# A change to a kernel

A Trainium2 kernel in raw Bass. Each change is traced through the code before it is run; then its result is given, and at the end why.

## The inputs

The reference program's inputs, by name, type and shape:

~~~text
x: float32 [1250, 1024]
src: int32 [20000]
dst: int32 [20000]
L0_gnn_W: float32 [1024, 1024]
L0_gnn_a: float32 [1, 2048]
L0_ffn_clip_x: float32 [1]
L0_ffn_clip_down: float32 [1]
L0_ffn_w_gate: float32 [352, 1024]
L0_ffn_w_up: float32 [352, 1024]
L0_ffn_w_down: float32 [1024, 352]
L1_gnn_W1: float32 [1024, 512]
L1_gnn_b1: float32 [512]
L1_gnn_Wg: float32 [4, 1024, 1]
L1_gnn_bg: float32 [4, 1]
L1_ffn_gate_w: float32 [16, 1024]
L1_ffn_w1: float32 [16, 1024, 512]
L1_ffn_w2: float32 [16, 512, 1024]
~~~

## The kernel

This version passes the check below. Parts that the changes do not touch are left out, as marked.

~~~python
from contextlib import ExitStack
import concourse.bass as bass
from concourse import mybir
ALU = mybir.AluOpType
ACT = mybir.ActivationFunctionType
AX_X = mybir.AxisListType.X
AX_XY = mybir.AxisListType.XY
F32 = mybir.dt.float32
F16 = mybir.dt.float16
BF16 = mybir.dt.bfloat16
I16 = mybir.dt.int16
I32 = mybir.dt.int32
U32 = mybir.dt.uint32
RMAX = bass.bass_isa.ReduceOp.absmax
P = 128
EPS = 1e-5
MAGIC = 1.5 * 2.0 ** 23
X_SCALE, W_SCALE = 2.0 ** 8, 2.0 ** 10
G_SCALE = 2.0 ** 6
A_SCALE = 2.0 ** 11
NO_NODE = 4096.0
QMAX = 127.0
class Steps:
    def __init__(self, eng, sem):
        self.eng, self.sem, self.base, self.n = eng, sem, 0, 0
# ... lines 26 to 33 left out
    def enter(self, item, per, items=1):
        self.start, self.per, self.items = self.base + self.n, per, items
        self.base, self.n = item * per + self.start, 0
    def leave(self, total):
        assert self.n == self.per * self.items, (self.n, self.per, self.items)
        self.base, self.n = self.start + total * self.per, 0
CREDIT = 2
def done(i):
    return i + (1 + CREDIT)
def freed(i):
    return i + 1
# ... lines 45 to 47 left out
def pairs(eng, n):
    return eng.Fori(0, n - 1, 2)
def gnn_moe_kernel(nc, x, src, dst, L0_gnn_W, L0_gnn_a, L0_ffn_clip_x, L0_ffn_clip_down, L0_ffn_w_gate,
                   L0_ffn_w_up, L0_ffn_w_down, L1_gnn_W1, L1_gnn_b1, L1_gnn_Wg, L1_gnn_bg,
                   L1_ffn_gate_w, L1_ffn_w1, L1_ffn_w2, out, x_rows):
    N, D = x.shape
    E = src.shape[0]
    NT = -(-N // P)
    NP = NT * P
    LAST = N - (NT - 1) * P
    KD = D // P
# ... lines 59 to 61 left out
    FF = L0_ffn_w_gate.shape[0]
    FC = -(-FF // P)
    H1 = L1_gnn_W1.shape[1]
    K1 = L1_gnn_Wg.shape[0]
    NE = L1_ffn_gate_w.shape[0]
    CAP = int(1.25 * N / NE)
# ... lines 68 to 70 left out
    with ctx:
        def sb(name, shape, dt):
            return ctx.enter_context(nc.sbuf_tensor(name, shape, dt))
        def sem(name):
            return ctx.enter_context(nc.semaphore(name))
# ... lines 76 to 78 left out
        BD = sb("BD", [P, 2 * NP], F32)
        PS = ctx.enter_context(nc.psum_tensor("PS", [P, 8, 512], F32))
        def part(at, size, dt=F32):
            a = arena[:, at:at + size]
            return a if dt is F32 else a.bitcast(dt)
        HB0 = 0
        CC0 = NT * D + 256
        CT0 = CC0 + NT * NP // 2
        GW0 = CT0 + NT * NP // 2
        C = part(CC0, NT * NP // 2, I16).rearrange("p (t n) -> p t n", t=NT)
# ... lines 89 to 93 left out
        W_lo = part(GW0 + KD * D // 2, KD * D // 2, F16).rearrange("p (k n) -> p k n", k=KD)
        junk = part(GW0 + KD * D, D)
        xn_stage = STG[:, 0:2 * D].rearrange("p (b d) -> p b d", b=2)
        xnT_stage = STG[:, 2 * D:4 * D].rearrange("p (b k n) -> p b k n", b=2, k=KD)
        ln_x = STG[:, D:2 * D]
        x_parts = STG[:, 2 * D:3 * D].bitcast(F16).rearrange("p (s d) -> p s d", s=2)
        xT_parts = STG[:, 3 * D:4 * D].bitcast(F16).rearrange("p (s k n) -> p s k n", s=2, k=KD)
        a_row = BD[:, 0:2 * D].rearrange("p (s d) -> p s d", s=2)
        alb = BD[:, 0:NP]
        diag = BD[:, NP:2 * NP]
        AT = STG[:, 0:2 * NP].rearrange("p (b t n) -> p b t n", b=2, t=NT)
        S = STG[:, 2 * NP:3 * NP].rearrange("p (t n) -> p t n", t=NT)
        FFP = FC * P
        wguT = part(GW0, KD * 2 * FFP // 2, BF16).rearrange("p (k s f) -> p k s f", k=KD, s=2)
        wdT = part(GW0 + 3072, FC * D // 2, BF16).rearrange("p (c d) -> p c d", c=FC)
        w_raw = part(GW0 + 4608, 2 * D).rearrange("p (b d) -> p b d", b=2)
        w_q = part(GW0 + 6656, D, BF16).rearrange("p (b d) -> p b d", b=2)
        tmp_m = part(GW0 + 7680, D)
        tmp_p = BD[:, NP:NP + D]
        gu_tmp = w_raw[:, :, 0:320]
        xqT = part(HB0, KD * NP // 2, BF16).rearrange("p (k n) -> p k n", k=KD)
        xq_stage = STG[:, 2 * D:3 * D].bitcast(BF16).rearrange("p (b d) -> p b d", b=2)
        hT = part(HB0 + 5120, FC * NP).rearrange("p (c n) -> p c n", c=FC)
        hq = part(HB0, FC * NP // 2, BF16).rearrange("p (c n) -> p c n", c=FC)
        W1_raw = part(CT0, KD * H1).rearrange("p (k n) -> p k n", k=KD)
        W1_hi = STG[:, 0:KD * H1 // 2].bitcast(F16).rearrange("p (k n) -> p k n", k=KD)
        W1_lo = STG[:, KD * H1 // 2:KD * H1].bitcast(F16).rearrange("p (k n) -> p k n", k=KD)
        G = part(HB0, NT * H1).rearrange("p (t h) -> p t h", t=NT)
        L0 = HB0 + NT * H1
        ln2 = part(L0, D)
        parts2 = part(L0 + D, 2 * D, F16).rearrange("p (b s d) -> p b s d", b=2, s=2)
        partsT2 = part(L0 + 3 * D, 2 * D, F16).rearrange("p (b s k n) -> p b s k n", b=2, s=2, k=KD)
        b1_row = part(CT0 + 4096, H1)
        wg_row = part(CT0 + 4608, 2 * H1).rearrange("p (s h) -> p s h", s=2)
        GS = part(CT0 + 5632, 2 * NT * H1, F16).rearrange("p (q s t h) -> p q s t h", q=2, s=2, t=NT)
        gs_raw = part(CT0, H1)
# ... lines 130 to 136 stand in the diff
        xg = Xf[0:CAP, 0:4 * D].rearrange("p (b d) -> p b d", b=4)
        xgn = Xf[0:CAP, 4 * D:6 * D].rearrange("p (b d) -> p b d", b=2)
        xgT = Xf[:, 6 * D:6 * D + 2 * KD * CAP].rearrange("p (b k c) -> p b k c", b=2, k=KD)
        ge = Xf[0:CAP, 8 * D:9 * D].rearrange("p (b f) -> p b f", b=2)
        geT = Xf[:, 9 * D:9 * D + 8 * CAP].rearrange("p (b k c) -> p b k c", b=2, k=4)
        o_stage = BD[0:CAP, 0:2 * D].rearrange("p (b d) -> p b d", b=2)
        gw_raw = BD[0:NE, 0:D]
        gwT = BD[:, D:D + KD * NE].rearrange("p (k e) -> p k e", k=KD)
        NR = 5 * NE
        slot_of = STG[:, 0:NT * CAP].rearrange("p (t c) -> p t c", t=NT)
        facts = STG[:, 2 * D:2 * D + NT * NR].rearrange("p (t q e) -> p t q e", t=NT, q=5)
        def route(i):
            return STG[:, 3 * D + i * NT * NE:3 * D + (i + 1) * NT * NE].rearrange("p (t e) -> p t e", t=NT)
        ident = sb("ident", [P, P], F32)
        tri = sb("tri", [P, P], F32)
        node_id = sb("node_id", [P, NT], F32)
        exp_id = sb("exp_id", [P, NE], F32)
        dis_in = sb("dis_in", [P, NT], F32)
        dis_out = sb("dis_out", [P, NT], F32)
# ... lines 156 to 162 stand in the diff
        valid = sb("valid", [P, NT], F32)
        first = sb("first", [P, NT], F32)
        wt = sb("wt", [P, NT], F32)
        rank1 = sb("rank1", [P, NT], F32)
        slots = sb("slots", [P, 5, NE], F32)
# ... lines 168 to 175 left out
        ones = sb("ones", [P, P], F32)
        zerosb = sb("zerosb", [P, 512], BF16)
        iota_n = sb("iota_n", [P, NP], F16)
        OH = 4
        oh_dst = sb("oh_dst", [P, OH, P], BF16)
        oh_src = sb("oh_src", [P, OH, NP], BF16)
# ... lines 182 to 197 left out
        RSTD = sb("RSTD", [P, NT], F32)
        NMR = sb("NMR", [P, NT], F32)
        AL = sb("AL", [P, 2, NT], F32)
# ... lines 201 to 264 left out
        row_stored = sem("row_stored")
# ... lines 266 to 282 left out
        yT_psum = sem("yT_psum")
# ... lines 284 to 294 left out
        NG, GN = NP // 320, 320
        W_ITEMS = 2 * FC + KD // 2
        assert W_ITEMS == NT
        w1_in = sem("w1_in")
# ... lines 299 to 303 left out
        w1_scaled = sem("w1_scaled")
        w1_hi_ready = sem("w1_hi_ready")
        w1_lo_ready = sem("w1_lo_ready")
        hi2_ready = sem("hi2_ready")
        lo2_ready = sem("lo2_ready")
        parts2_psum = sem("parts2_psum")
        parts2T_ready = sem("parts2T_ready")
        gs_made = sem("gs_made")
        tanh2_ready = sem("tanh2_ready")
        aw_ready = sem("aw_ready")
# ... lines 314 to 319 stand in the diff
        uv_ready = sem("uv_ready")
        sum2_ready = sem("sum2_ready")
        agg2_psum = sem("agg2_psum")
        g_ready = sem("g_ready")
        xl_added = sem("xl_added")
# ... lines 325 to 329 left out
        lg_psum = sem("lg_psum")
# ... lines 331 to 350 left out
        ge_ready = sem("ge_ready")
        geT_psum = sem("geT_psum")
        geT_ready = sem("geT_ready")
        m2_psum = sem("m2_psum")
        o_ready = sem("o_ready")
# ... lines 356 to 361 stand in the diff
        def _(sp):
# ... lines 363 to 369 stand in the diff
                sp.sem_inc(s, 16)
            sp.wait_ge(pad_set, 1)
            for s, e in enumerate((dst, src)):
                full = P * P
                rows = (E - full) // P
                rest = E - full - rows * P
                sp.dma_start(edges_i[:, s, 0, :], e[0:full].rearrange("(t e) -> t e", e=P)).then_inc(edges_in, 16)
                sp.dma_start(edges_i[0:rows, s, 1, :],
                             e[full:full + rows * P].rearrange("(t e) -> t e", e=P)).then_inc(edges_in, 16)
                if rest:
                    sp.dma_start(edges_i[rows:rows + 1, s, 1, 0:rest],
# ... lines 381 to 391 left out
            for i in range(W_ITEMS):
                b = i % 2
                sp.wait_ge(w_rounded, freed(i))
# ... lines 395 to 407 left out
            sp.wait_ge(x_updated, NT + CREDIT)
            sp.dma_start(W1_raw, L1_gnn_W1.rearrange("(k p) n -> p k n", p=P)).then_inc(w1_in, 16)
            sp.dma_start(b1_row, L1_gnn_b1.partition_broadcast(P)).then_inc(b1_in, 16)
            sp.dma_start(bg_row[:], L1_gnn_bg.rearrange("k o -> (k o)").partition_broadcast(P)).then_inc(b1_in, 16)
            for k in range(K1):
                if k:
                    sp.wait_ge(uv_ready, k * NT)
# ... lines 415 to 440 left out
        def _(pool):
# ... lines 442 to 455 left out
            nc.gpsimd.memset(ones[:], 1.0).then_inc(consts, 1)
# ... lines 457 to 466 left out
            nc.gpsimd.tensor_copy(identb[:], ident[:]).then_inc(consts, 1)
            nc.gpsimd.tensor_copy(identh[:], ident[:]).then_inc(consts, 1)
# ... lines 469 to 487 left out
            with pool.Fori(1, NT - 1) as t:
                ps.enter(t - 1, 1)
# ... lines 490 to 492 left out
                ps.leave(NT - 2)
# ... lines 494 to 497 left out
            for i in range(W_ITEMS):
                b = i % 2
                pool.wait_ge(w_scaled, i + 1)
                pool.wait_ge(wT_psum, freed(i))
# ... lines 502 to 506 left out
                for raw, inv, _ in parts:
                    ps(nc.gpsimd.tensor_scalar(raw, raw, inv, MAGIC, ALU.mult, ALU.add))
                ps.wait()
                for raw, _, q in parts:
                    last = nc.gpsimd.tensor_scalar(q, raw, -MAGIC, 1.0, ALU.add, ALU.mult)
# ... lines 512 to 514 left out
                    nc.gpsimd.memset(w_raw[FF % P:P, b, :], 0.0).then_inc(wpad_set, 1)
                    pool.wait_ge(wpad_set, b + 1)
            pool.wait_ge(var_ready, 1)
            rstd()
            for n in range(2):
                pool.wait_ge(max_ready, n + 1)
# ... lines 521 to 528 stand in the diff
                pool.wait_ge(d_scaled, done(t + j))
                xt = X[:, bass.ds(t + j, 1), :].squeeze(1)
                nc.gpsimd.tensor_tensor(xt, xt, w_raw[:, j, :], ALU.add).then_inc(d_added, 1)
            with pairs(pool, NT) as t:
                add_down(t, 0)
                add_down(t, 1)
# ... lines 535 to 538 left out
            def gs_low(k, t, j):
                n = k * NT + j
                pool.wait_ge(gs_made, done(t + n))
                q = k % 2
                nc.gpsimd.tensor_tensor(GS[:, q, 1, bass.ds(t + j, 1), :].squeeze(1), gs_raw,
                                        GS[:, q, 0, bass.ds(t + j, 1), :].squeeze(1), ALU.subtract).then_inc(gs_ready, 1)
            with pool.Fori(0, NT) as t:
                pool.wait_ge(x1_ready, done(t))
                xl = X[:, bass.ds(t, 1), 0:HD].squeeze(1)
                nc.gpsimd.tensor_tensor(xl, xl, G[:, bass.ds(t, 1), :].squeeze(1), ALU.add).then_inc(xl_added, 1)
                gs_low(0, t, 0)
            for k in range(1, K1):
                with pool.Fori(0, NT) as t:
# ... lines 552 to 578 left out
        def _(dve):
# ... lines 580 to 585 left out
            def variances(scale=1.0):
# ... lines 587 to 590 left out
                v.tensor_scalar(var_e[:], MV[:, :, 1], EPS, scale ** -2, ALU.add, ALU.mult).then_inc(var_ready, 1)
# ... lines 592 to 618 left out
            v.tensor_tensor(rng_f[:, 1, :, :], rng_f[:, 1, :, :], cross[:, 0, :, :],
                            ALU.add).then_inc(rng_ready, 1)
# ... lines 621 to 655 left out
            def h_dot(t, s):
                st(v.scalar_tensor_tensor(out=junk, in0=hbuf[:, bass.ds(t, 1), :].squeeze(1),
                                          scalar=1.0, in1=a_row[:, s, :], op0=ALU.mult, op1=ALU.mult,
                                          accum_out=AL[:, s, bass.ds(t, 1)]))
# ... lines 660 to 694 left out
            def row_of(column):
                n = column.shape[1]
                st.wait()
                v.tensor_tensor(diag[:, 0:n * P].rearrange("p (t n) -> p t n", n=P),
                                ident[:].unsqueeze(1).broadcast_to([P, n, P]),
                                column.unsqueeze(2).broadcast_to([P, n, P]), ALU.mult).then_inc(diag_ready, 1)
            def columns_of(i):
                return bass.ds(i * P, P)
            def weights(i, j):
                cols = columns_of(i + j)
                dve.wait_ge(at_ready, i + (j + CREDIT))
                v.tensor_tensor(S, alb[:, cols].unsqueeze(1).broadcast_to([P, NT, P]),
                                AL[:, 1, :].unsqueeze(2).broadcast_to([P, NT, P]), ALU.add).then_inc(sum_ready, 1)
# ... lines 708 to 711 left out
                dve.wait_ge(agg_psum, freed(i + j))
                v.tensor_tensor(AT[:, j, :, :], S, CT[:, :, cols], ALU.mult).then_inc(at_ready, 1)
                dve.wait_ge(at_ready, done(i + j))
                v.tensor_reduce(at_sum[:, j, :], AT[:, j, :, :].rearrange("p t n -> p n t"), AX_X,
                                ALU.add).then_inc(at_summed, 1)
            def aggregate(i, j):
# ... lines 718 to 728 left out
                v.tensor_tensor(xt, xt, tmp_p, ALU.add).then_inc(x_updated, 1)
# ... lines 730 to 734 left out
            def ffn_scales(i, j):
                dve.wait_ge((wraw_in0, wraw_in1)[j], i * 8 + 16)
                if isinstance(i, int) and i >= 2 * FC:
                    w = slice(2 * (i + j - FC), 2 * (i + j - FC) + 2)
                    rows = w_raw[:, j, 0:2 * FF].rearrange("p (r f) -> p r f", r=2)
                else:
                    w = bass.ds(i + j, 1)
                    rows = w_raw[:, j, :]
# ... lines 743 to 750 left out
            dve.wait_ge(row_stored, 1)
# ... lines 752 to 788 left out
            def round_x(t, j):
                dve.wait_ge(y_ready, done(t + j))
                dve.wait_ge(yT_psum, freed(t + j))
                y = xn_stage[:, j, :]
                st.link(v.tensor_scalar(y, y, QMAX, -QMAX - 1, ALU.min, ALU.max))
                v.tensor_scalar(xq_stage[:, j, :], y, MAGIC, -MAGIC, ALU.add, ALU.add).then_inc(yq_ready, 1)
# ... lines 795 to 808 left out
            with pairs(dve, NG) as g:
                st.enter(g, FC, 2)
# ... lines 811 to 813 left out
                st.leave(NG)
            dve.wait_ge(hT_ready, FC * NG + CREDIT)
# ... lines 816 to 819 left out
            row_of(s_down[:])
            st.link(v.tensor_scalar(hT, hT, -QMAX - 1, MAGIC, ALU.max, ALU.add))
            v.tensor_scalar(hq, hT, -MAGIC, None, ALU.add).then_inc(hq_ready, 1)
            def down(t, j):
                dve.wait_ge(d_psum, done(t + j))
                dve.wait_ge(d_added, freed(t + j))
# ... lines 826 to 831 left out
            dve.wait_ge(row_stored, 2)
            down(0, 0)
            with pairs(dve, NT - 2) as t:
                st.enter(t, 2, 2)
                down(t, 1)
                down_stats(t, 0)
                down(t + 2, 0)
                down_stats(t, 1)
                st.leave(NT - 2)
            down(NT - 2, 1)
            down_stats(NT - 2, 0)
# ... lines 843 to 854 stand in the diff
                                ALU.subtract).then_inc(lo2_ready, 1)
            def x1_out(t, j):
                dve.wait_ge(x1_psum, done(t + j))
                rows = G[:, bass.ds(t + j, 1), :].squeeze(1)
# ... lines 859 to 865 stand in the diff
            st(v.tensor_scalar(dis_in[:], dis[:], G_SCALE, None, ALU.mult))
            v.tensor_scalar(dis_out[:], dis[:], 1.0 / G_SCALE, None, ALU.mult).then_inc(dis_scaled, 1)
            lo_part(0, 0)
            lo_part(0, 1)
            with pairs(dve, NT - 2) as t:
                st.enter(t, 1, 2)
                for j in range(2):
# ... lines 873 to 880 stand in the diff
                v.scalar_tensor_tensor(out=s, in0=s, scalar=A_SCALE, in1=C[:, :, columns_of(c + j)], op0=ALU.mult,
                                       op1=ALU.mult).then_inc(aw_ready, 1)
            def weights_low(k, c, j):
                dve.wait_ge(aw_hi_ready, done(c + (k * NT + j)))
                v.scalar_tensor_tensor(out=AP[:, j % 2, 1, :, :], in0=AP[:, j % 2, 0, :, :], scalar=-A_SCALE,
                                       in1=SS[:, j % 2, :, :], op0=ALU.mult, op1=ALU.add).then_inc(aw_lo_ready, 1)
            def gather_edges(k, c, j):
                dve.wait_ge(agg2_psum, done(c + (k * NT + j)))
                rows = G[:, bass.ds(c + j, 1), :].squeeze(1)
                st.link(v.tensor_scalar(agg_row, PS[:, 5 + j, :], 1.0 / A_SCALE, None, ALU.mult))
                st.link(v.tensor_tensor(agg_row, agg_row, PS[:, 3 + j, :], ALU.add))
                v.scalar_tensor_tensor(out=rows, in0=agg_row, scalar=dis_out[:, bass.ds(c + j, 1)], in1=rows,
# ... lines 893 to 915 stand in the diff
                        weights_low(k, c, j + 1)
                        edge_weights(k, c, j + 2)
# ... lines 918 to 925 stand in the diff
                dve.wait_ge(lg_psum, done(t + j))
                v.tensor_copy(LG[:, bass.ds(t + j, 1), :].squeeze(1), PS[:, j, 0:NE]).then_inc(lg_ready, 1)
            dve.wait_ge(gwT_psum, 1)
            v.tensor_copy(gwT, PS[:, 2, 0:KD * NE].rearrange("p (k e) -> p k e", k=KD)).then_inc(gwT_ready, 1)
            def xnT_out(t, j):
                dve.wait_ge(xnT_psum, done(t + j))
                dve.wait_ge(lg_psum, freed(t + j))
# ... lines 933 to 935 left out
            with pairs(dve, NT - 2) as t:
# ... lines 937 to 943 left out
            dve.wait_ge(lg_ready, NT + CREDIT)
# ... lines 945 to 952 left out
            st.link(v.tensor_tensor(mask, mask, ids, ALU.add))
            st.link(v.tensor_reduce(first[:], mask, AX_X, ALU.min))
            st.link(v.tensor_tensor(mask, mask, first[:].unsqueeze(2).broadcast_to(of_experts), ALU.is_equal))
# ... lines 956 to 958 left out
            st.link(v.tensor_reduce(wt[:], diff, AX_X, ALU.add))
# ... lines 960 to 986 left out
            def xgT_out(e, j):
                dve.wait_ge(xgT_psum, done(e + j))
                dve.wait_ge(m1_psum, freed(e + j))
                v.tensor_copy(xgT[:, j % 2, :, :].rearrange("p (a k) c -> p a (k c)", a=2),
                              PS[:, 0:2, 0:4 * CAP]).then_inc(xgT_ready, 1)
            def geT_out(e, j):
                dve.wait_ge(geT_psum, done(e + j))
                dve.wait_ge(m2_psum, freed(e + j))
                v.tensor_copy(geT[:, j % 2, :, :].rearrange("p k c -> p (k c)"), PS[:, 4, 0:4 * CAP]
                              ).then_inc(geT_ready, 1)
            def rows_made(e, j):
# ... lines 998 to 1000 left out
                v.scalar_tensor_tensor(out=o_stage[:, j % 2, :],
# ... lines 1002 to 1004 left out
                                       op0=ALU.mult, op1=ALU.add).then_inc(o_ready, 1)
# ... lines 1006 to 1021 left out
        def _(act):
            a = nc.scalar
            act.wait_ge(consts, CONSTS)
            def ln_out(t):
# ... lines 1026 to 1028 left out
                ln_steps(a.activation(ln_x, X[:, c, :].squeeze(1), ACT.Identity,
                                      scale=RSTD[:, c], bias=NMR[:, c]))
# ... lines 1031 to 1033 left out
            def ct_out(t):
                act.wait_ge(ct_psum, t + 1)
                wait_from(act, ct_stored, t)
                a.activation(ct_stage, PS[:, 0:3, :].rearrange("p a n -> p (a n)")[:, 0:NP],
                             ACT.Identity, accum_out=deg[:, bass.ds(t, 1)]).then_inc(ct_staged, 1)
            def h_out(t):
                act.wait_ge(h_psum, t + 1)
                a.activation(hbuf[:, bass.ds(t, 1), :].squeeze(1), PS[:, 4:6, :].rearrange("p a n -> p (a n)"),
                             ACT.Copy, scale=1.0 / (X_SCALE * W_SCALE)).then_inc(h_ready, 1)
# ... lines 1043 to 1056 left out
            a.activation(W_hi[:, h, :], W_raw[:, h, :], ACT.Copy, scale=W_SCALE).then_inc(w_hi_ready, 1)
# ... lines 1058 to 1076 left out
            def row_out(n, w):
                act.wait_ge(row_psum, n)
                a.copy((alb if n != 2 else tmp_m)[:, 0:w],
                       PS[:, 0:-(-w // 512), :].rearrange("p a n -> p (a n)")[:, 0:w]).then_inc(row_stored, 1)
            def exp_weights(i, j):
                act.wait_ge(sum_ready, i * 2 + (2 * j + 2))
                a.activation(S, S, ACT.Exp, scale=-1.0).then_inc(act_out, 1)
# ... lines 1084 to 1088 left out
            a.activation(sig[:], clips[:], ACT.Tanh, scale=0.5).then_inc(sig_ready, 1)
            def ffn_weights_out(i, j):
                act.wait_ge(wT_psum, done(i + j))
                bank = PS[:, 6 + j, :].bitcast(BF16).rearrange("p (k n) -> p k n", n=P)
                if isinstance(i, int) and i >= 2 * FC:
# ... lines 1094 to 1102 left out
            with pairs(act, 2 * FC) as i:
# ... lines 1104 to 1117 left out
            def y_out(t, j):
                act.wait_ge(yq_ready, freed(t + j))
                a.activation(xn_stage[:, j, :], X[:, bass.ds(t + j, 1), :].squeeze(1), ACT.Identity,
                             scale=qscale[:, bass.ds(t + j, 1)], bias=qbias[:, bass.ds(t + j, 1)]).then_inc(y_ready, 1)
            def yT_out(t, j):
# ... lines 1123 to 1128 stand in the diff
                y_out(t, 1)
                yT_out(t, 0)
                y_out(t + 2, 0)
                yT_out(t, 1)
# ... lines 1133 to 1140 stand in the diff
                for n in range(2 * FC):
                    j = n % 2
                    act.wait_ge(gu_psum, done(g * FC + n))
                    a.activation(gu_tmp[:, j, :], PS[:, 2 * j, 0:GN], ACT.Tanh,
                                 scale=s_half[:, n % FC:n % FC + 1]).then_inc(tanh_ready, 1)
            row_out(2, D)
            def ln_out2(t, j):
                c = bass.ds(t + j, 1)
                act.wait_ge(lo2_ready, t + (j + CREDIT))
                steps(a.activation(ln2, X[:, c, :].squeeze(1), ACT.Identity, scale=RSTD[:, c], bias=NMR[:, c]))
                steps.wait()
                act.wait_ge(parts2_psum, freed(t + j))
                a.copy(parts2[:, j % 2, 0, :], ln2).then_inc(hi2_ready, 1)
            def xT_out2(t, j):
                act.wait_ge(parts2_psum, done(t + j))
                act.wait_ge(x1_psum, freed(t + j))
                b = j % 2
                a.copy(partsT2[:, b].rearrange("p s k n -> p s (k n)"),
                       PS[:, 4 + 2 * b:6 + 2 * b, :].bitcast(F16)).then_inc(parts2T_ready, 1)
            def scaled_rows(t, j, n):
                rows = G[:, bass.ds(t + j, 1), :].squeeze(1)
                by = dis_in[:, bass.ds(t + j, 1)]
                if n == 0:
                    act.wait_ge(x1_ready, done(t + j))
                else:
                    act.wait_ge(g_ready, done(t + (j + (n - 1) * NT)))
                act.wait_ge(gs_ready, t + (j + n * NT + CREDIT))
                steps(a.mul(gs_raw, rows, by))
                steps.wait()
                a.copy(GS[:, n % 2, 0, bass.ds(t + j, 1), :].squeeze(1), gs_raw).then_inc(gs_made, 1)
            steps = ln_steps
# ... lines 1172 to 1194 stand in the diff
                act.wait_ge(aw_ready, done(c + (k * NT + j)))
# ... lines 1196 to 1226 stand in the diff
                             scale=RSTD[:, bass.ds(t + j, 1)], bias=NMR[:, bass.ds(t + j, 1)]).then_inc(xn_ready, 1)
            act.wait_ge(nmr_ready, 3)
            with pairs(act, NT) as t:
                xn_later(t, 0)
                xn_later(t, 1)
            act.wait_ge(soft_in, 1)
            a.activation(route(0), route(0), ACT.Exp).then_inc(soft_out, 1)
            def xgn_out(e, j):
                act.wait_ge(xgT_psum, freed(e + j))
                a.activation(xgn[:, j % 2, :], xg[:, bass.ds((e + j) % 4, 1), :].squeeze(1), ACT.Identity,
                             scale=slots[0:CAP, 3, bass.ds(e + j, 1)],
                             bias=slots[0:CAP, 4, bass.ds(e + j, 1)]).then_inc(xgn_ready, 1)
            def gelu_out(e, j):
                act.wait_ge(m1_psum, done(e + j))
                act.wait_ge(geT_psum, freed(e + j))
# ... lines 1242 to 1248 left out
            with act.Fori(0, NE - 5, 4) as e:
# ... lines 1250 to 1260 left out
        def _(pe):
            t_ = nc.tensor
# ... lines 1263 to 1342 left out
            def row_products(n, w):
                pe.wait_ge(diag_ready, n)
                for g in range(-(-w // 512)):
                    c = min(512, w - 512 * g)
                    last = t_.matmul(PS[:, g, 0:c], ones[:], diag[:, 512 * g:512 * g + c], start=True, stop=True)
                last.then_inc(row_psum, 1)
            def agg_products(i, j):
                pe.wait_ge(at_ready, done(i + j))
                pe.wait_ge(x_updated, freed(i + j))
# ... lines 1352 to 1360 left out
            pe.wait_ge(row_stored, 1)
            def ffn_weight_transposes(i, j):
                pe.wait_ge(w_rounded, done(i + j))
                pe.wait_ge(wT_stored, freed(i + j))
# ... lines 1365 to 1385 left out
            def y_transposes(t, j):
                pe.wait_ge(yq_ready, done(t + j))
                pe.wait_ge(yT_stored, freed(t + j))
# ... lines 1389 to 1391 left out
                last.then_inc(yT_psum, 1)
            pe.wait_ge(x_updated, NT + CREDIT)
# ... lines 1394 to 1396 left out
            pe.wait_ge(yT_stored, NT + CREDIT)
            pe.wait_ge(wT_stored, W_ITEMS + CREDIT)
            with pairs(pe, NG) as g:
                for n in range(2 * FC):
                    i, c, j = n // FC, n % FC, n % 2
                    pe.wait_ge(hT_ready, freed(g * FC + n))
                    for s in range(2):
                        for k in range(KD):
                            last = t_.matmul(PS[:, 2 * j + s, 0:GN], wguT[:, k, s, c * P:(c + 1) * P],
                                             xqT[:, k, bass.ds((g + i) * GN, GN)], start=(k == 0), stop=(k == KD - 1))
                    last.then_inc(gu_psum, 1)
            pe.wait_ge(hT_ready, FC * NG + CREDIT)
            row_products(2, D)
            pe.wait_ge(hq_ready, 1)
            pe.wait_ge(row_stored, 2)
            def down_products(t, j):
                pe.wait_ge(d_scaled, freed(t + j))
                for c in range(FC):
                    n = min(P, FF - c * P)
                    for g in range(2):
                        last = t_.matmul(PS[:, 2 * j + g, :], hq[0:n, c, bass.ds((t + j) * P, P)],
                                         wdT[0:n, c, g * HD:(g + 1) * HD], start=(c == 0), stop=(c == FC - 1))
                last.then_inc(d_psum, 1)
            with pairs(pe, NT) as t:
                down_products(t, 0)
                down_products(t, 1)
            def part_transposes2(t, j):
                pe.wait_ge(lo2_ready, done(t + j))
                pe.wait_ge(parts2T_ready, freed(t + j))
                b = j % 2
                for s in range(2):
                    bank = PS[:, 4 + 2 * b + s, :].bitcast(F16)
                    for k in range(KD):
                        last = t_.transpose(bank[:, k * P:(k + 1) * P], parts2[:, b, s, k * P:(k + 1) * P], identh[:])
                last.then_inc(parts2_psum, 1)
            def x1_products(t, j):
                pe.wait_ge(parts2T_ready, done(t + j))
# ... lines 1434 to 1457 stand in the diff
                    last = t_.matmul(PS[:, 5 + j, :], AP[:, j, 1, t, :], GS[:, q, 0, t, :],
# ... lines 1459 to 1469 stand in the diff
                for k in range(KD):
                    last = t_.transpose(PS[:, 4 + 2 * j + k // 4, (k % 4) * P:(k % 4 + 1) * P],
                                        xn_stage[:, j, k * P:(k + 1) * P], ident[:])
                last.then_inc(xnT_psum, 1)
            pe.wait_ge(gw_in, 16)
            for k in range(KD):
                last = t_.transpose(PS[:, 2, k * NE:(k + 1) * NE], gw_raw[:, k * P:(k + 1) * P], ident[0:NE, 0:NE])
            last.then_inc(gwT_psum, 1)
            def logit_products(t, j):
                pe.wait_ge(xnT_ready, done(t + j))
                pe.wait_ge(lg_ready, freed(t + j))
                for k in range(KD):
                    last = t_.matmul(PS[:, j, 0:NE], xnT_stage[:, j, k, :], gwT[:, k, :],
                                     start=(k == 0), stop=(k == KD - 1))
                last.then_inc(lg_psum, 1)
            pe.wait_ge(gwT_ready, 1)
            pe.wait_ge(g_ready, K1 * NT + CREDIT)
            transposes(0, 0)
            with pairs(pe, NT - 2) as t:
# ... lines 1489 to 1495 left out
            pe.wait_ge(xnT_ready, NT + CREDIT)
            pe.wait_ge(mask_ready, 1)
            chosen = route(1).rearrange("p t e -> p (t e)")
            t_.matmul(PS[:, 3, 0:NT * NE], tri[:], chosen, start=True, stop=True)
            t_.matmul(PS[:, 4, 0:NT * NE], ones[:], chosen, start=True, stop=True).then_inc(rank_psum, 1)
            pe.wait_ge(cast_ready, 1)
            for t in range(NT):
                last = t_.matmul(PS[0:CAP, 5, 0:NR], slot_of[:, t, :], facts[:, t, :, :].rearrange("p q e -> p (q e)"),
# ... lines 1504 to 1506 left out
            def in_transposes(e, j):
                pe.wait_ge(xgn_ready, done(e + j))
                pe.wait_ge(xgT_ready, e + (j + CREDIT))
# ... lines 1510 to 1513 left out
            def into_experts(e, j):
                pe.wait_ge((we1_in0, we1_in1)[j % 2], (e + j) // 2 * 16 + 32)
                pe.wait_ge(xgT_ready, done(e + j))
                pe.wait_ge(ge_ready, freed(e + j))
# ... lines 1518 to 1522 left out
            def out_transposes(e, j):
                pe.wait_ge(ge_ready, done(e + j))
                pe.wait_ge(geT_ready, e + (j + CREDIT))
# ... lines 1526 to 1529 left out
            def out_of_experts(e, j):
                pe.wait_ge((we2_in0, we2_in1)[j % 2], (e + j) // 2 * 16 + 32)
                pe.wait_ge(geT_ready, done(e + j))
                pe.wait_ge(o_ready, e + (j + CREDIT))
# ... lines 1534 to 1574 left out
~~~

## The check

Each version is built for the chip and then run in the instruction-level simulator with its race detector on. The run must end, and the outputs must be finite and agree with the reference within bounds. A version can fail by a data race, a semaphore race, a deadlock, NaN or inf, wrong values, a read of memory that it has not written, or a refusal by the build. The simulator fills memory that was never written with NaN and refuses most reads of bytes that still belong to an earlier tile.

## Change 1, to the kernel above

~~~diff
--- before.py
+++ after.py
@@ -130,7 +130,9 @@
         SS = part(CT0 + H1, 2 * NP).rearrange("p (b t n) -> p b t n", b=2, t=NT)
         AP = STG[:, 0:2 * NP].bitcast(F16).rearrange("p (b s t n) -> p b s t n", b=2, s=2, t=NT)
         agg_row = part(CT0 + H1 + 2 * NP, H1)
-        dot_out = BD[:, NP:NP + H1]
+        dot_out = part(CT0 + 2 * H1 + 2 * NP, H1)
+        u_diag = part(HB0 + NT * D, 2 * P).rearrange("p (b n) -> p b n", b=2)
+        u_row = BD[:].rearrange("p (q n) -> p q n", q=2)
         W1E = arena[:].rearrange("p (b s k f) -> p b s k f", b=4, s=2, f=512)[:, :, 0]
         W2E = arena[:].rearrange("p (b s m) -> p b s m", b=4, s=2)[:, :, 1].rearrange("p b (k d) -> p b k d", k=4)
         Xf = X[:].rearrange("p t d -> p (t d)")
@@ -156,7 +158,6 @@
         dis = sb("dis", [P, NT], F32)
         bg_row = sb("bg_row", [P, K1], F32)
         U = sb("U", [P, NT], F32)
-        UB = sb("UB", [P, NT], F32)
         V = sb("V", [P, 2, NT], F32)
         LG = sb("LG", [P, NT, NE], F32)
         lg_top = sb("lg_top", [P, NT], F32)
@@ -314,6 +315,13 @@
         aw_hi_ready = sem("aw_hi_ready")
         aw_lo_ready = sem("aw_lo_ready")
         at_summed = sem("at_summed")
+        diag2_ready = sem("diag2_ready")
+        u_psum = sem("u_psum")
+        u_stored = sem("u_stored")
+        early_tanh = sem("early_tanh")
+        early_aw = sem("early_aw")
+        early_hi = sem("early_hi")
+        early_lo = sem("early_lo")
         x1_psum = sem("x1_psum")
         x1_ready = sem("x1_ready")
         gs_ready = sem("gs_ready")
@@ -356,6 +364,7 @@
         sent0 = sem("sent0")
         sent1 = sem("sent1")
         CONSTS = 13
+        FT = NT - 2
         CG = -(-NT // 4)
         block = ctx.enter_context(nc.Block())
         @block.sync
@@ -363,7 +372,7 @@
             for s in (oh_free, xn_ready, xnT_psum, xnT_ready,
                       act_out, at_ready, agg_psum, x_updated, w_rounded, wT_psum, wT_stored, y_ready, yq_ready, yT_psum,
                       yT_stored, gu_psum, tanh_ready, hT_ready, d_psum, d_scaled, d_added, x1_psum, x1_ready, hi2_ready, lo2_ready, parts2_psum, parts2T_ready,
-                      gs_ready, gs_made, aw_ready, aw_hi_ready, aw_lo_ready, agg2_psum, g_ready, lg_psum,
+                      gs_ready, gs_made, diag2_ready, u_psum, u_stored, aw_ready, aw_hi_ready, aw_lo_ready, agg2_psum, g_ready, lg_psum,
                       lg_ready, xgn_ready, xgT_psum, xgT_ready, m1_psum, ge_ready, geT_psum, geT_ready, m2_psum, o_ready):
                 sp.sem_inc(s, CREDIT)
             for s in (we1_in0, we1_in1, we2_in0, we2_in1):
@@ -521,8 +530,6 @@
                 nc.gpsimd.partition_all_reduce(top[:, 2 * n + 1:2 * n + 2], top[:, 2 * n:2 * n + 1], P,
                                                RMAX).then_inc(max_all, 1)
                 if n == 0:
-                    pool.wait_ge(w1_in, 16)
-                    nc.gpsimd.tensor_scalar(W1_raw, W1_raw, W_SCALE, None, ALU.mult).then_inc(w1_scaled, 1)
                     pool.wait_ge(w1_hi_ready, 1)
                     nc.gpsimd.tensor_tensor(W1_lo, W1_raw, W1_hi, ALU.subtract).then_inc(w1_lo_ready, 1)
             def add_down(t, j):
@@ -843,12 +850,15 @@
             down_stats(NT - 2, 1)
             variances(X_SCALE)
             means(2)
-            def dots(rows, t, q):
+            def dots(rows, k, t, j):
+                c = bass.ds(t + j, 1)
                 st(v.scalar_tensor_tensor(out=dot_out, in0=rows, scalar=1.0, in1=wg_row[:, 0, :], op0=ALU.mult,
-                                          op1=ALU.mult, accum_out=U[:, bass.ds(t, 1)]))
+                                          op1=ALU.mult, accum_out=U[:, c]))
                 st.wait()
                 v.scalar_tensor_tensor(out=dot_out, in0=rows, scalar=1.0, in1=wg_row[:, 1, :], op0=ALU.mult,
-                                       op1=ALU.mult, accum_out=V[:, q, bass.ds(t, 1)]).then_inc(uv_ready, 1)
+                                       op1=ALU.mult, accum_out=V[:, k % 2, c]).then_inc(uv_ready, 1)
+                dve.wait_ge(u_psum, freed(t + (j + k * NT)))
+                v.tensor_scalar(u_diag[:, j, :], ident[:], U[:, c], None, ALU.mult).then_inc(diag2_ready, 1)
             def lo_part(t, j):
                 dve.wait_ge(hi2_ready, done(t + j))
                 v.tensor_tensor(parts2[:, j % 2, 1, :], ln2, parts2[:, j % 2, 0, :],
@@ -859,7 +869,7 @@
                 v.scalar_tensor_tensor(out=rows, in0=PS[:, j, :], scalar=1.0 / (X_SCALE * W_SCALE), in1=b1_row,
                                        op0=ALU.mult, op1=ALU.add).then_inc(x1_ready, 1)
                 dve.wait_ge(x1_ready, done(t + j))
-                dots(rows, t + j, 0)
+                dots(rows, 0, t, j)
             dve.wait_ge(b1_in, 32)
             dve.wait_ge(wg_in, 16)
             dve.wait_ge(dis_ready, 1)
@@ -873,8 +883,6 @@
                     lo_part(t, j + 2)
                     x1_out(t, j)
                 st.leave(NT - 2)
-            x1_out(NT - 2, 0)
-            x1_out(NT - 2, 1)
             def edge_weights(k, c, j):
                 dve.wait_ge(tanh2_ready, c + (k * NT + j + 1))
                 s = SS[:, j % 2, :, :]
@@ -893,23 +901,43 @@
                                        op0=ALU.mult, op1=ALU.add).then_inc(g_ready, 1)
                 dve.wait_ge(g_ready, done(c + (k * NT + j)))
                 if k + 1 < K1:
-                    dots(rows, c + j, (k + 1) % 2)
+                    dots(rows, k + 1, c, j)
                 else:
                     xr = X[:, bass.ds(c + j, 1), HD:D].squeeze(1)
                     v.tensor_tensor(xr, xr, rows, ALU.add).then_inc(x_final, 1)
                     dve.wait_ge(x_final, c + (j + 1))
                     row_stats(c + j)
+            def early_weights(k):
+                for j in range(2):
+                    dve.wait_ge(early_tanh, 2 * k + j + 1)
+                    s = SS[:, j, 0:FT, :]
+                    v.scalar_tensor_tensor(out=s, in0=s, scalar=A_SCALE, in1=C[:, 0:FT, j * P:(j + 1) * P],
+                                           op0=ALU.mult, op1=ALU.mult).then_inc(early_aw, 1)
+            def early_low(k):
+                dve.wait_ge(early_hi, k + 1)
+                v.scalar_tensor_tensor(out=AP[:, 0, 1, 0:FT, :], in0=AP[:, 0, 0, 0:FT, :], scalar=-A_SCALE,
+                                       in1=SS[:, 0, 0:FT, :], op0=ALU.mult, op1=ALU.add).then_inc(early_lo, 1)
+            def late_weights(k):
+                for j in range(2):
+                    dve.wait_ge(tanh2_ready, k * NT + j + 1)
+                    s = SS[:, j, FT:NT, :]
+                    v.scalar_tensor_tensor(out=s, in0=s, scalar=A_SCALE, in1=C[:, FT:NT, j * P:(j + 1) * P],
+                                           op0=ALU.mult, op1=ALU.mult).then_inc(aw_ready, 1)
+                    if j == 0:
+                        dve.wait_ge(aw_hi_ready, done(k * NT))
+                        v.scalar_tensor_tensor(out=AP[:, 0, 1, FT:NT, :], in0=AP[:, 0, 0, FT:NT, :], scalar=-A_SCALE,
+                                               in1=SS[:, 0, FT:NT, :], op0=ALU.mult,
+                                               op1=ALU.add).then_inc(aw_lo_ready, 1)
+            x1_out(NT - 2, 0)
+            early_weights(0)
+            x1_out(NT - 2, 1)
+            early_low(0)
+            late_weights(0)
             dve.wait_ge(xl_added, NT)
             for k in range(K1):
                 per = 3 if k + 1 < K1 else 4
-                dve.wait_ge(uv_ready, (k + 1) * NT)
-                st(v.tensor_scalar(UB[:], U[:], bg_row[:, k:k + 1], None, ALU.add))
-                row_of(UB[:])
                 if k + 1 < K1:
                     dve.wait_ge(wg_in, 16 * (k + 2))
-                edge_weights(k, 0, 0)
-                edge_weights(k, 0, 1)
-                weights_low(k, 0, 0)
                 with pairs(dve, NT - 2) as c:
                     st.enter(c, per, 2)
                     for j in range(2):
@@ -918,8 +946,14 @@
                         gather_edges(k, c, j)
                     st.leave(NT - 2)
                 weights_low(k, NT - 2, 1)
+                if k + 1 < K1:
+                    early_weights(k + 1)
                 gather_edges(k, NT - 2, 0)
+                if k + 1 < K1:
+                    early_low(k + 1)
                 gather_edges(k, NT - 2, 1)
+                if k + 1 < K1:
+                    late_weights(k + 1)
             variances()
             means(3)
             def logits_out(t, j):
@@ -1123,6 +1157,8 @@
                 act.wait_ge(yT_psum, done(t + j))
                 a.copy(xqT[:, :, bass.ds((t + j) * P, P)],
                        PS[:, 4 + j, :].bitcast(BF16).rearrange("p (k n) -> p k n", n=P)).then_inc(yT_stored, 1)
+            act.wait_ge(w1_in, 16)
+            a.mul(W1_raw, W1_raw, W_SCALE).then_inc(w1_scaled, 1)
             act.wait_ge(qs_ready, 1)
             y_out(0, 0)
             with pairs(act, NT - 2) as t:
@@ -1133,8 +1169,8 @@
             y_out(NT - 2, 1)
             yT_out(NT - 2, 0)
             yT_out(NT - 2, 1)
+            act.wait_ge(yT_psum, NT + CREDIT)
             act.wait_ge(w1_scaled, 1)
-            act.wait_ge(yT_psum, NT + CREDIT)
             a.copy(W1_hi, W1_raw).then_inc(w1_hi_ready, 1)
             act.wait_ge(qs_ready, 2)
             with pairs(act, NG) as g:
@@ -1172,23 +1208,15 @@
             act.wait_ge(nmr_ready, 2)
             act.wait_ge(dis_scaled, 1)
             act.wait_ge(w1_lo_ready, 1)
-            ln_out2(0, 0)
-            ln_out2(0, 1)
-            xT_out2(0, 0)
-            with pairs(act, NT - 2) as t:
-                steps.enter(t, 2, 2)
-                for j in range(2):
-                    ln_out2(t, j + 2)
-                    xT_out2(t, j + 1)
-                    scaled_rows(t, j, 0)
-                steps.leave(NT - 2)
-            xT_out2(NT - 2, 1)
-            scaled_rows(NT - 2, 0, 0)
-            scaled_rows(NT - 2, 1, 0)
+            def u_out(k, t, j):
+                act.wait_ge(u_psum, done(t + (j + k * NT)))
+                a.activation(u_row[:, k % 2, bass.ds((t + j) * P, P)], PS[:, 2, 0:P],
+                             ACT.Identity, bias=bg_row[:, k:k + 1]).then_inc(u_stored, 1)
             def tanh_weights(k, c, j):
                 act.wait_ge(aw_lo_ready, freed(c + (k * NT + j)))
+                act.wait_ge(u_stored, done(c + (k * NT + j)))
                 for t in range(NT):
-                    last = a.activation(SS[:, j % 2, t, :], alb[:, bass.ds((c + j) * P, P)], ACT.Tanh,
+                    last = a.activation(SS[:, j % 2, t, :], u_row[:, k % 2, bass.ds((c + j) * P, P)], ACT.Tanh,
                                         bias=V[:, k % 2, t:t + 1])
                 last.then_inc(tanh2_ready, 1)
             def weights_high(k, c, j):
@@ -1196,31 +1224,81 @@
                 act.wait_ge(agg2_psum, freed(c + (k * NT + j)))
                 a.activation(AP[:, j % 2, 0, :, :], SS[:, j % 2, :, :], ACT.Copy,
                              scale=1.0 / A_SCALE).then_inc(aw_hi_ready, 1)
+            def first_tanhs(k, j, tiles, sem):
+                for t in tiles:
+                    last = a.activation(SS[:, j, t, :], u_row[:, k % 2, j * P:(j + 1) * P], ACT.Tanh,
+                                        bias=V[:, k % 2, t:t + 1])
+                last.then_inc(sem, 1)
+            def next_round(k):
+                act.wait_ge(uv_ready, k * NT + FT)
+                act.wait_ge(aw_lo_ready, k * NT + CREDIT)
+                act.wait_ge(u_stored, k * NT + 2 + CREDIT)
+                act.wait_ge(w1_lo_ready, 1)
+                first_tanhs(k, 0, range(FT), early_tanh)
+                first_tanhs(k, 1, range(FT), early_tanh)
+                u_out(k, NT - 4, 1)
+                if k == 0:
+                    act.wait_ge(x1_psum, NT + CREDIT)
+                else:
+                    act.wait_ge(agg2_psum, k * NT - 1 + CREDIT)
+                act.wait_ge(early_aw, 2 * k + 1)
+                a.activation(AP[:, 0, 0, 0:FT, :], SS[:, 0, 0:FT, :], ACT.Copy,
+                             scale=1.0 / A_SCALE).then_inc(early_hi, 1)
+                scaled_rows(NT - 2, 0, k)
+                u_out(k, NT - 2, 0)
+                scaled_rows(NT - 2, 1, k)
+                act.wait_ge(uv_ready, (k + 1) * NT)
+                first_tanhs(k, 0, range(FT, NT), tanh2_ready)
+                first_tanhs(k, 1, range(FT, NT), tanh2_ready)
+                act.wait_ge(aw_ready, done(k * NT))
+                a.activation(AP[:, 0, 0, FT:NT, :], SS[:, 0, FT:NT, :], ACT.Copy,
+                             scale=1.0 / A_SCALE).then_inc(aw_hi_ready, 1)
+                weights_high(k, 0, 1)
+                tanh_weights(k, 0, 2)
+                u_out(k, NT - 2, 1)
+            def round_item(k, c, j):
+                weights_high(k, c, j + 2)
+                tanh_weights(k, c, j + 3)
+                if k + 1 < K1:
+                    scaled_rows(c, j, k + 1)
+            ln_out2(0, 0)
+            ln_out2(0, 1)
+            xT_out2(0, 0)
+            def x1_item(t, j):
+                ln_out2(t, j + 2)
+                xT_out2(t, j + 1)
+                scaled_rows(t, j, 0)
+            x1_item(0, 0)
+            x1_item(0, 1)
+            u_out(0, 0, 0)
+            with act.Fori(2, NT - 3, 2) as t:
+                steps.enter(t - 2, 2, 2)
+                for j in range(2):
+                    x1_item(t, j)
+                    u_out(0, t, j - 1)
+                steps.leave(NT - 4)
+            xT_out2(NT - 2, 1)
+            next_round(0)
             for k in range(K1):
                 more = k + 1 < K1
-                row_out(3 + k, NP)
-                act.wait_ge(row_stored, 3 + k)
-                tanh_weights(k, 0, 0)
-                tanh_weights(k, 0, 1)
-                weights_high(k, 0, 0)
-                weights_high(k, 0, 1)
-                tanh_weights(k, 0, 2)
-                with pairs(act, NT - 4) as c:
-                    steps.enter(c, int(more), 2)
+                round_item(k, 0, 0)
+                round_item(k, 0, 1)
+                if more:
+                    u_out(k + 1, 0, 0)
+                with act.Fori(2, NT - 5, 2) as c:
+                    steps.enter(c - 2, int(more), 2)
                     for j in range(2):
-                        weights_high(k, c, j + 2)
-                        tanh_weights(k, c, j + 3)
+                        round_item(k, c, j)
                         if more:
-                            scaled_rows(c, j, k + 1)
-                    steps.leave(NT - 4)
-                c = NT - 4
-                for j in range(4):
-                    if j < 2:
-                        weights_high(k, c, j + 2)
-                    if j < 1:
-                        tanh_weights(k, c, j + 3)
-                    if more:
-                        scaled_rows(c, j, k + 1)
+                            u_out(k + 1, c, j - 1)
+                    steps.leave(NT - 6)
+                round_item(k, NT - 4, 0)
+                weights_high(k, NT - 4, 3)
+                if more:
+                    u_out(k + 1, NT - 4, -1)
+                    scaled_rows(NT - 4, 1, k + 1)
+                    u_out(k + 1, NT - 4, 0)
+                    next_round(k + 1)
             def xn_later(t, j):
                 act.wait_ge(xnT_psum, freed(t + j))
                 a.activation(xn_stage[:, j, :], X[:, bass.ds(t + j, 1), :].squeeze(1), ACT.Identity,
@@ -1434,24 +1512,38 @@
                 pe.wait_ge(x1_ready, freed(t + j))
                 for k in range(KD):
                     for xs, w in ((0, W1_hi), (0, W1_lo), (1, W1_hi)):
-                        last = t_.matmul(PS[:, j, :], partsT2[:, j, xs, k, :], w[:, k, :],
+                        last = t_.matmul(PS[:, j % 2, :], partsT2[:, j % 2, xs, k, :], w[:, k, :],
                                          start=(k == 0 and w is W1_hi and xs == 0), stop=(k == KD - 1 and xs == 1))
                 last.then_inc(x1_psum, 1)
             pe.wait_ge(d_scaled, NT + CREDIT)
             pe.wait_ge(w1_lo_ready, 1)
+            def u_product(k, t, j):
+                pe.wait_ge(diag2_ready, done(t + (j + k * NT)))
+                pe.wait_ge(u_stored, t + (j + k * NT + CREDIT))
+                t_.matmul(PS[:, 2, 0:P], ones[:], u_diag[:, j % 2, :], start=True, stop=True).then_inc(u_psum, 1)
             part_transposes2(0, 0)
+            part_transposes2(0, 1)
+            x1_products(0, 0)
             with pairs(pe, NT - 2) as t:
                 for j in range(2):
-                    part_transposes2(t, j + 1)
-                    x1_products(t, j)
-            part_transposes2(NT - 2, 1)
-            x1_products(NT - 2, 0)
+                    part_transposes2(t, j + 2)
+                    x1_products(t, j + 1)
+                    u_product(0, t, j)
             x1_products(NT - 2, 1)
+            u_product(0, NT - 2, 0)
             def edge_products(k, c, j):
-                pe.wait_ge(aw_lo_ready, done(c + (k * NT + j)))
+                first = isinstance(c, int) and c + j == 0
+                if first:
+                    pe.wait_ge(early_lo, k + 1)
+                    pe.wait_ge(gs_ready, k * NT + FT + CREDIT)
+                else:
+                    pe.wait_ge(aw_lo_ready, done(c + (k * NT + j)))
                 pe.wait_ge(g_ready, freed(c + (k * NT + j)))
-                q = k % 2
+                q, j = k % 2, j % 2
                 for t in range(NT):
+                    if first and t == FT:
+                        pe.wait_ge(aw_lo_ready, done(k * NT))
+                        pe.wait_ge(gs_ready, (k + 1) * NT + CREDIT)
                     for s in range(2):
                         t_.matmul(PS[:, 3 + j, :], AP[:, j, 0, t, :], GS[:, q, s, t, :],
                                   start=(t == 0 and s == 0), stop=(t == NT - 1 and s == 1))
@@ -1459,11 +1551,17 @@
                                      start=(t == 0), stop=(t == NT - 1))
                 last.then_inc(agg2_psum, 1)
             for k in range(K1):
-                row_products(3 + k, NP)
-                pe.wait_ge(gs_ready, (k + 1) * NT + CREDIT)
-                with pairs(pe, NT) as c:
-                    edge_products(k, c, 0)
-                    edge_products(k, c, 1)
+                more = k + 1 < K1
+                edge_products(k, 0, 0)
+                u_product(k, NT - 2, 1)
+                with pairs(pe, NT - 2) as c:
+                    for j in range(2):
+                        edge_products(k, c, j + 1)
+                        if more:
+                            u_product(k + 1, c, j)
+                edge_products(k, NT - 2, 1)
+                if more:
+                    u_product(k + 1, NT - 2, 0)
             def transposes(t, j):
                 pe.wait_ge(xn_ready, done(t + j))
                 pe.wait_ge(xnT_ready, freed(t + j))
~~~

### Trace

1. Hunks in order.
 - Views: `dot_out` moves to `CT0 + 2*H1 + 2*NP`. `u_diag` is new at `HB0 + NT*D`, and `u_row` is new over all of BD. `UB` goes.
 - Semaphores: `diag2_ready`, `u_psum`, `u_stored` are credited with 2. `early_tanh/aw/hi/lo` are not. `FT = NT-2`.
 - Pool loses the W1 scaling; ACT gains it before `y_out`.
 - DVE: `dots` writes a diagonal per tile. `early_weights`, `early_low` and `late_weights` replace the round head; UB and `row_of` go.
 - ACT: `u_out`, `first_tanhs`, `next_round`, `round_item`, re-split loops.
 - PE: `u_product` in bank 2, `edge_products` split at FT, `row_products(3+k)` gone.

2. Sizes. `W_ITEMS == NT` with KD=8 gives NT=10, FC=3, NP=1280, H1=512. So CC0=10496, CT0=16896, FT=8. SS is 17408..19968, `agg_row` ends at 20480, `dot_out` is 20480..20992, and `b1_row` starts at 20992. `u_diag` is 10240..10496, between `partsT2` (8192..10240) and C. `u_row` is two rows of 1280 in BD's 2560. Nothing live in the printed views overlaps.

3. Does `dot_out` or SS trample W1_raw (16896..20992)? The first `dots` follows `x1_psum`, whose matmuls follow `pe.wait_ge(w1_lo_ready, 1)`, after Pool's last read of W1_raw. The first SS write follows `act.wait_ge(w1_lo_ready, 1)`. Closed.

4. W1 scaling on ACT: `w1_in` 16 needs SP past `x_updated` NT+2, which is complete before layer-0 FFN work. SP's item waits reach `w_rounded` 10, items 0 to 7, produced before this point. SP lines 395-407 are left out. The in-place mul is followed by `wait_ge(w1_scaled, 1)` before `a.copy(W1_hi, W1_raw)`; Pool reads after `w1_hi_ready`. Ordered.

5. The `u` ring. Item n: DVE waits `u_psum` >= n+1, so n-1 products are done and item n-2 has left `u_diag[:, j]`. PE waits `diag2_ready` >= n+3 (diagonal n written) and `u_stored` >= n+2 (n copies out of bank 2). ACT waits `u_psum` >= n+3. U is read after `st.wait()`. Single-buffered bank 2 is protected both ways, and `u_diag` parity is j on both sides.

6. Who makes each u index on ACT? k=0: 0; Fori(2,7,2) gives t=2,4,6 and indices 1,2,3,4,5,6; `next_round` gives 7,8,9. Later k: 0; Fori(2,5,2) gives c=2,4 and 1..4; then `u_out(k+1,6,-1)`=5, 6, and 7,8,9. PE: loop 0..7, 8, then 9 after `edge_products(k,0,0)`. All match. Bias `bg_row` is ordered by DVE's `b1_in` 32 through `diag2_ready` and `u_psum`.

7. Step counters. x1 loop: `enter(t-2,2,2)`, four steps a trip, `leave(6)` is 12 steps over three trips. Round loop: `enter(c-2, int(more), 2)`, `leave(4)`, two trips. DVE: `dots` still makes one `st` step, so `per` 1, 3 and 4 stand.

8. Does the x1 pipeline lock? PE runs T0 T1 x0, then T2 x1 u0, T3 x2 u1. ACT in `x1_item(0,1)` needs T1, T2 and `x1_ready` of item 1, then `u_out(0)`. T3 needs lo(3), from hi(3), issued earlier in the same item. u1 needs `u_stored` 3, from `u_out(0)`. DVE `dots(2)` needs u0; `dots(3)` needs u1. Middle: ACT item 4 needs T5, after u2, which needs `u_out(1)`, already issued. Last trip: T9, x8, u7; then x9 needs `xT_out2(NT-2,1)`, issued before `next_round(0)`. No cycle.

9. `next_round(0)`: `uv_ready` 8 comes from `x1_out` of item 7. The early tanhs read V 0..7 and u columns 0,1 (`u_stored` 4). `u_out(7)`. `x1_psum` 12 means every read of W1_hi/W1_lo in STG is over before AP is written. `early_aw` 1 comes after `x1_out(8)`, whose `u_psum` 9 means u6: done. DVE `x1_out(9)` needs u7: done. Late tanhs follow `uv_ready` 10. `late_weights` j=0 gives `aw_ready` 3, ACT copies rows FT.., `aw_hi_ready` 3, low, `aw_lo_ready` 3. `tanh_weights(0,2)` waits `aw_lo_ready` 3. `u_out(9)` needs edge 0 then u9; edge 0 needs only what precedes. No cycle.

10. `weights_high(k,0,1)` copies all of SS[:,1], including the early part, yet ACT waits only `early_aw` 2k+1. Is the j=1 early write ordered? Its `aw_ready` increment sits on a later DVE instruction; the Trainium skill describes VectorE as a strict FIFO whose next op does not start until the pipe empties, so completion order holds. `early_low` reads its own engine's SS through `early_aw`, `early_hi`, a real semaphore path. The late half goes through `aw_ready`, `aw_hi_ready`.

11. Handover to round k+1. ACT waits `uv_ready` (k+1)*10+8 (gathers 0..7) and `aw_lo_ready` (k+1)*10+2, all ten lows, so both SS slots are free. `agg2_psum` (k+1)*10+1 is nine products, item 8 included, so AP[:,0] is free. PE reaches edge 8 on gather 6. DVE gives `early_aw` before gather 8; `early_low` waits `early_hi`, issued before `scaled_rows(8)`; gather 9 needs edge 9 and u7. Each is already available. AP[:,1] waits `agg2_psum` freed, item 9.

12. Middle trip, round with `more`: ACT c=2,j=0 does high 4, tanh 5, scaled 2, `u_out(1)`. PE edge 2 then u1 needs diagonal 1 and stored 0; gather 2 needs u0, gather 3 needs u1. All advance. In the last round no u work follows u9.

13. PE split: early tiles wait `early_lo` and `gs_ready` k*10+10 (GS tiles 0..7); tiles 8,9 wait `aw_lo_ready` done and all GS. Loop calls use `j % 2`, giving AP and banks 3/4, 5/6 that match `gather_edges`. At k=0 bank 5's last ACT reader precedes `parts2T_ready` done(9), on which PE has waited. `gwT` in bank 2 follows edge 9, which follows tanh 9, which waits `u_stored` of item 9.

14. GS reuse: `scaled_rows(0,·,k+1)` follows gather (k,0), hence PE's finished round k-1. G is rewritten only after `xl_added` NT and all `gs_ready`. `u_row` and V alternate by k%2. The late SP loads (415-440) are left out; the new regions' last reads precede `aw_ready` of item 9 or the later `x_final`, as C and G require.

15. Forecast: no fault was found. The riskiest access is the full-tile copy of SS[:,1] in `weights_high(k,0,1)`, closed by `aw_ready` done on the later instruction of the same in-order engine. Remaining doubt lies in unseen SP waits. A pass is expected.

Verdict before the run: it passes the check (chance of passing: 84 in 100).

### Result

The version passed the check.

## Why change 1 passed

A near version failed with a data race:

~~~text
PsumBankConflict: PSUM bank conflict (core 0): PE WRITE(PS) and the earlier Activation READ(PS) both use PSUM bank 2, partitions 0-31, and nothing orders them: the earlier instruction is Activation instruction #177 and engine PE is only synchronized with Activation instructions through #174.
Prior Instruction I-3159 : ACT Activation wait:S[u_psum]>=3 out=[dt.float32@BD_set:[[2560, 128], [1, 128]]] in=[dt.float32@PS_set+1024:[[4096, 128], [1, 128]], dt.float32@bg_row_set:[[4, 128], [1, 1]], 1, 0] func=ActivationFunctionType.Identity  update:S[u_stored]++1
[cut]
~~~

From that version to this one:

~~~diff
--- before.py
+++ after.py
@@ -531,6 +531,4 @@
                                                RMAX).then_inc(max_all, 1)
                 if n == 0:
-                    pool.wait_ge(w1_in, 16)
-                    nc.gpsimd.tensor_scalar(W1_raw, W1_raw, W_SCALE, None, ALU.mult).then_inc(w1_scaled, 1)
                     pool.wait_ge(w1_hi_ready, 1)
                     nc.gpsimd.tensor_tensor(W1_lo, W1_raw, W1_hi, ALU.subtract).then_inc(w1_lo_ready, 1)
@@ -1160,4 +1158,6 @@
                 a.copy(xqT[:, :, bass.ds((t + j) * P, P)],
                        PS[:, 4 + j, :].bitcast(BF16).rearrange("p (k n) -> p k n", n=P)).then_inc(yT_stored, 1)
+            act.wait_ge(w1_in, 16)
+            a.mul(W1_raw, W1_raw, W_SCALE).then_inc(w1_scaled, 1)
             act.wait_ge(qs_ready, 1)
             y_out(0, 0)
@@ -1170,6 +1170,6 @@
             yT_out(NT - 2, 0)
             yT_out(NT - 2, 1)
+            act.wait_ge(yT_psum, NT + CREDIT)
             act.wait_ge(w1_scaled, 1)
-            act.wait_ge(yT_psum, NT + CREDIT)
             a.copy(W1_hi, W1_raw).then_inc(w1_hi_ready, 1)
             act.wait_ge(qs_ready, 2)
@@ -1211,5 +1211,5 @@
             def u_out(k, t, j):
                 act.wait_ge(u_psum, done(t + (j + k * NT)))
-                a.activation(u_row[:, k % 2, bass.ds((t + j) * P, P)], PS[:, 2, j % 2 * P:(j % 2 + 1) * P],
+                a.activation(u_row[:, k % 2, bass.ds((t + j) * P, P)], PS[:, 2, 0:P],
                              ACT.Identity, bias=bg_row[:, k:k + 1]).then_inc(u_stored, 1)
             def tanh_weights(k, c, j):
@@ -1520,8 +1520,6 @@
             def u_product(k, t, j):
                 pe.wait_ge(diag2_ready, done(t + (j + k * NT)))
-                pe.wait_ge(u_stored, freed(t + (j + k * NT)))
-                b = j % 2
-                t_.matmul(PS[:, 2, b * P:(b + 1) * P], ones[:], u_diag[:, b, :], start=True,
-                          stop=True).then_inc(u_psum, 1)
+                pe.wait_ge(u_stored, t + (j + k * NT + CREDIT))
+                t_.matmul(PS[:, 2, 0:P], ones[:], u_diag[:, j % 2, :], start=True, stop=True).then_inc(u_psum, 1)
             part_transposes2(0, 0)
             part_transposes2(0, 1)
~~~

The tightest place is PSUM bank 2, the only bank for the `u` rows. `u_product` of item n now waits `pe.wait_ge(u_stored, t + (j + k * NT + CREDIT))`, value n+2. The count starts at 2, so all n earlier copies by `u_out` have completed before PE writes the bank.

The near version waited `freed(...)`, n+1, which leaves copy n-1 open, and put the items in alternate halves `PS[:, 2, b * P:(b + 1) * P]`. Disjoint columns do not help. The PSUM page of the Trainium skill guards by bank × 32-partition quadrant, and the message applies the same test: "both use PSUM bank 2, partitions 0-31".

The ACT instruction named waits `u_psum` >= 3, which is `done(0)`, and reads at +1024 = 2 × 512, so it is the copy of item 0. The PE write is not named; it is likely item 1, whose wait `freed(1)` = 2 was met by the credit alone. PE was ordered with ACT only through #174, and the read is #177. In this version item 1 waits for 3, the value which that copy posts.

In the other direction `u_out` waits `done(n)` on `u_psum`, and `u_diag` keeps two slots guarded by `freed(n)` on `u_psum`. The W1 scaling moved from Pool to ACT in the same step; the message does not concern it.

The trace in hindsight. Step 5 decided it: `u_stored` >= n+2 means n copies out of bank 2, and the near run shows that one fewer is a conflict. The recount bears out steps 2, 6, 7, 9, 11 and 13: sizes, u indices 0 to 9, twelve steps, semaphore values. Step 15 ranked the `SS[:,1]` copy as riskiest, while the near fault lay in step 5's bank.

Step 10 rested on VectorE starting an op only after the pipe empties; the skill adds that "a next op that is not held starts earlier", so completion order there is inferred. The checker accepted that access; on a chip it is not run. The pass settles, for the checker, the left-out SP lines on which steps 4 and 14 leaned.

To carry over. When a small matmul result is passed between PE and ACT through one PSUM bank and the same 32-partition quadrants, count the reader's semaphore for the whole bank: two column halves with a two-deep credit still conflict, so the writer must wait for every earlier copy.
